# A change to a kernel

A Trainium2 kernel in raw Bass. Each change is traced through the code before it is run; then its result is given, and at the end why.

## The inputs

From the reference program:

~~~python
kernel_name = 'mk_decoder_preln_d1_seqx_r4_d7a339'
~~~

The reference program's inputs, by name, type and shape:

~~~text
x: float32 [8, 256, 512]
ctx_2048: float32 [8, 256, 512]
L0_attn_q_w: float32 [512, 512]
L0_attn_q_b: float32 [512]
L0_attn_k_w: float32 [512, 512]
L0_attn_k_b: float32 [512]
L0_attn_v_w: float32 [512, 512]
L0_attn_v_b: float32 [512]
L0_attn_o_w: float32 [512, 512]
L0_attn_o_b: float32 [512]
L0_xattn_ssm_kernel: float32 [32, 512]
L0_xattn_D: float32 [32]
L0_ffn_gate_weight: float32 [16, 512]
L0_ffn_expert_bias: float32 [16]
L0_ffn_gate_proj: float32 [16, 256, 512]
L0_ffn_up_proj: float32 [16, 256, 512]
L0_ffn_down_proj: float32 [16, 512, 256]
L0_ffn_shared_gate: float32 [256, 512]
L0_ffn_shared_up: float32 [256, 512]
L0_ffn_shared_down: float32 [512, 256]
~~~

## The kernel

This version passes the check below. Parts that the changes do not touch are left out, as marked.

~~~python
from contextlib import ExitStack
import numpy as np
import concourse.bass as bass
from concourse import mybir
F32 = mybir.dt.float32
F32R = mybir.dt.float32r
I32 = mybir.dt.int32
U32 = mybir.dt.uint32
ALU = mybir.AluOpType
ACT = mybir.ActivationFunctionType
AX_X = mybir.AxisListType.X
AX_XY = mybir.AxisListType.XY
P = 128
B, S, D = 8, 256, 512
NT = B * S // P
TPB = S // P
DC = D // P
HEADS, HD = 16, 32
CH, CD = 32, 8
NPAIR = CD * (CD + 1) // 2
GPD = P // HD
NE, I_FF = 16, 256
# ... lines 23 to 30 left out
LN_EPS = 1e-5
# ... lines 32 to 37 left out
def decoder_program(nc, x, ctx2, qwT, kwT, vwT, owT, q_b, k_b, v_b, o_b, ssm, dskip, gateT, ebias,
                    gu_w, dn_w, c_ident, c_block, c_head, c_lt4, c_tri, c_free, c_slotk,
                    c_tok, out):
    with ExitStack() as ctx:
# ... lines 42 to 49 left out
        kpad_d = nc.dram_tensor("kpad_d", (CH, KPAD + 1), F32).ap()
        xs_d = nc.dram_tensor("xs_d", (B * S + SLOT, D + NE), F32).ap()
        PS = ctx.enter_context(nc.psum_tensor("PS", [P, 8, 512], F32))
        X = sb("X", [P, NT, D])
        ident = sb("ident", [P, P])
        nhalf = sb("nhalf", [P, TPB])
# ... lines 56 to 65 left out
        QY, QYr = sb_twice("QY", [P, DC, B, S])
        wstage = QY[:].rearrange("p c b s -> p (c b s)").rearrange("p (w c n) -> p w c n", w=4, c=DC)
# ... lines 68 to 75 left out
        ob = sb1("ob", [P, D])
        block = sb1("block", [P, P])
        headm = sb1("headm", [P, GPD])
        stt = [sb1(f"bn_stat{i}", [P, TPB, 6]) for i in range(2)]
        mv = [sb1(f"mean_var{i}", [P, TPB, 2]) for i in range(2)]
        ve = [sb1(f"var_eps{i}", [P, TPB]) for i in range(2)]
        rs = [sb1(f"rstd{i}", [P, TPB]) for i in range(2)]
        xn = [sb1(f"xn{i}", [P, TPB, D]) for i in range(2)]
# ... lines 84 to 98 left out
        xo = xn[1]
        kpad = prod[0][:].rearrange("p c b n -> p (c b n)")[0:CH, 0:KPAD + 1]
        dsk = sb1("dsk", [CH, 1])
# ... lines 102 to 112 left out
        bn = [sem(f"ln{i}_bn") for i in range(2)]
        mvs = [sem(f"ln{i}_mv") for i in range(2)]
        ves = [sem(f"ln{i}_ve") for i in range(2)]
        rss = [sem(f"ln{i}_rstd") for i in range(2)]
        xns = [sem(f"ln{i}_xn") for i in range(2)]
        trs = [sem(f"ln{i}_transposed") for i in range(2)]
        xT_hi, xT_lo = sem("xT_hi"), sem("xT_lo")
        nqb_done, km_done = sem("nqb_done"), sem("km_done")
        q_ps, q_neg, q_act, qp_done = sem("q_ps"), sem("q_neg"), sem("q_act"), sem("qp_done")
        k_ps, kt_done, k_act, kp_done = sem("k_ps"), sem("kt_done"), sem("k_act"), sem("kp_done")
        v_ps, v_done = sem("v_ps"), sem("v_done")
        kv_ps, kv_done = sem("kv_ps"), sem("kv_done")
        att_ps, dn_done, rd_done, at_done = sem("att_ps"), sem("dn_done"), sem("rd_done"), sem("at_done")
# ... lines 126 to 133 stand in the diff
        def wait_apart(eng, semaphore, value):
            if eng.engine not in passed:
                passed[eng.engine] = sem(f"passed_{len(passed)}")
            eng.wait_ge(semaphore, value)
            eng.sem_inc(passed[eng.engine], 1)
        def load_toeplitz(sp, h, k):
            sp.dma_start(Tz[k][:], bass.AP(tensor=kpad_d.tensor, offset=h * (KPAD + 1), ap=[[1, P], [1, D]])
                         ).then_inc(tz_in[k], 16)
        def load_context(sp, h, k):
            sp.dma_start(C2[k][:], ctx2[h].rearrange("p c b j -> p (c b) j")).then_inc(c2_in[k], 16)
        def products(pool, i, k):
            pool.wait_ge(c2_in[k], 16 * (i + 1))
# ... lines 146 to 149 left out
            nc.gpsimd.tensor_tensor(o[:, :, 0:4 * CD].rearrange("p a (s j) -> p a s j", s=4),
                                    a[:, :, 0:CD].unsqueeze(2).broadcast_to([P, LB, 4, CD]), shifted,
                                    ALU.mult).then_inc(prod_done[k], 1)
            nc.gpsimd.tensor_tensor(o[:, :, 4 * CD:], a[:, :, 0:4], a[:, :, 4:8], ALU.mult).then_inc(prod_done[k], 1)
# ... lines 154 to 157 left out
        def convolve(pe, i, k, chunks=range(DC)):
            pe.wait_ge(prod_done[k], 2 * (i + 1))
            pe.wait_ge(tz_in[k], 16 * (i + 1))
            pe.wait_ge(y_read[k], 2 * i)
            for c in chunks:
                for m in range(c + 1):
                    mm = pe.matmul(PS[:, DC * k + c].rearrange("p (b n) -> p b n", n=YGAP)[:, :, 0:NPAIR],
                                   Tz[k][:, (c - m) * P:(c - m + 1) * P], prod[k][:, m], start=(m == 0), stop=(m == c))
                mm.then_inc(conv_ps[k], 1)
        @block_.sync
        def _(sp):
            def load_x(a, b, i):
                sp.dma_start(X[:, TPB * a:TPB * b], x[a:b].rearrange("b (t p) n -> p (b t) n", p=P)).then_inc(x_in[i], 16)
# ... lines 171 to 179 left out
            sp.dma_start(ob[:], bcast_rows(o_b)).then_inc(consts_in, 16)
# ... lines 181 to 196 left out
            load_context(sp, 2, 0)
            sp.wait_ge(prod_done[1], 2)
            load_context(sp, 3, 1)
            sp.wait_ge(conv_ps[0], DC)
            load_toeplitz(sp, 2, 0)
            sp.wait_ge(prod_done[0], 4)
            load_context(sp, 4, 0)
            sp.wait_ge(conv_ps[1], DC)
            load_toeplitz(sp, 3, 1)
        def rstd(pool, ln, b):
            wait_apart(pool, mvs[ln], TPB * (b + 1))
# ... lines 208 to 213 stand in the diff
            nc.gpsimd.memset(nhalf[:], -0.5).then_inc(memsets, 1)
            nc.gpsimd.memset(v1[:, :, :, P:P + 1], 1.0).then_inc(memsets, 1)
            pool.wait_ge(memsets, 3)
            rstd(pool, 0, 0)
            pool.wait_ge(w_hi, 2)
            nc.gpsimd.tensor_tensor(WL[:, 1], wstage[:, 1], WH[:, 1].bitcast(F32), ALU.subtract).then_inc(ko_lo, 1)
            rstd(pool, 0, 1)
            pool.wait_ge(w_hi, 4)
            nc.gpsimd.tensor_tensor(WL[:, 3], wstage[:, 3], WH[:, 3].bitcast(F32), ALU.subtract).then_inc(ko_lo, 1)
            pool.wait_ge(ssm_in, 32)
            nc.gpsimd.tensor_tensor(kpad[:, P - 1:P], kpad[:, P - 1:P], dsk[:], ALU.add).then_inc(kpad_done, 1)
            wait_apart(pool, kpad_out, 16)
            products(pool, 0, 0)
            with pool.Fori(1, B - 1) as b:
                rstd(pool, 0, b + 1)
                rstd(pool, 1, b - 1)
            pool.wait_ge(qp_done, B)
# ... lines 231 to 237 stand in the diff
                act.wait_ge(w_in[i], 16)
                act.activation(WH[:, i], wstage[:, i], ACT.Copy).then_inc(w_hi, 1)
            def x_hi(b):
                for t in range(TPB):
                    act.wait_ge(trs[0], TPB * b + t + 1)
                    act.activation(xTh[:, :, t * P:(t + 1) * P], PS[:, 6 + t].rearrange("p (c n) -> p c n", c=DC),
                                   ACT.Copy).then_inc(xT_hi, 1)
            def q_evac(b):
                for c in range(DC):
                    act.wait_ge(q_ps, DC * b + 2 * (c // 2) + 2)
                    ps = PS[:, 4 + c // 2, (c % 2) * S:(c % 2 + 1) * S]
                    act.activation(qE[:, c], ps, ACT.Relu, scale=-1.0, bias=nqb[:, c:c + 1]).then_inc(q_neg, 1)
                    act.activation(qR[:, c], ps, ACT.Relu, bias=qb[:, c:c + 1]).then_inc(q_act, 1)
                act.wait_ge(q_neg, DC * (b + 1))
                act.activation(qE[:], qE[:], ACT.Exp, scale=-1.0).then_inc(q_act, 1)
            def k_evac(b):
                for t in range(TPB):
                    act.wait_ge(km_done, TPB * b + t + 1)
                    act.activation(kE[:, t], kE[:, t], ACT.Exp).then_inc(k_act, 1)
            def a_hi(b):
                for t in range(TPB):
# ... lines 259 to 266 stand in the diff
            def step(b, first=False, last=False):
                q_evac(b)
                if not (isinstance(b, int) and b < 2):
                    qy_evac(b - 2)
                k_evac(b)
                if not first:
                    a_hi(b - 1)
                if not last:
                    x_hi(b + 1)
            split_hi(0)
            x_hi(0)
            for i in range(1, 4):
                split_hi(i)
            act.wait_ge(nqb_done, 1)
            step(0, first=True)
            step(1)
            with act.Fori(2, B - 1) as b:
                step(b)
# ... lines 285 to 291 stand in the diff
                for t in range(TPB):
                    if ln == 0:
                        i = b if isinstance(b, int) and b < 2 else 2
                        wait_apart(dve, x_in[i], 32 if i == 0 else 16)
                    else:
                        wait_apart(dve, x1_done, TPB * b + t + 1)
                    dve.bn_stats(stt[ln][:, t], X[:, TPB * b + t]).then_inc(bn[ln], 1)
                    wait_apart(dve, bn[ln], TPB * b + t + 1)
                    dve.bn_aggr(mv[ln][:, t], stt[ln][:, t]).then_inc(mvs[ln], 1)
            def ln_norm(ln, b):
                dve.wait_ge(rss[ln], b + 1)
                dve.wait_ge(trs[ln], TPB * b)
                for t in range(TPB):
                    dve.tensor_scalar(xn[ln][:, t], X[:, TPB * b + t], mv[ln][:, t, 0:1], rs[ln][:, t:t + 1],
                                      ALU.subtract, ALU.mult).then_inc(xns[ln], 1)
            def x_lo(b):
                for t in range(TPB):
                    dve.wait_ge(xT_hi, TPB * b + t + 1)
                    dve.tensor_tensor(xTl[:, :, t * P:(t + 1) * P], PS[:, 6 + t].rearrange("p (c n) -> p c n", c=DC),
                                      xTh[:, :, t * P:(t + 1) * P].bitcast(F32), ALU.subtract).then_inc(xT_lo, 1)
            def qp(b):
                dve.wait_ge(q_act, (DC + 1) * (b + 1))
                dve.tensor_tensor(qpT[:], qE[:], qR[:], ALU.add).then_inc(qp_done, 1)
            def k_bias(b):
                for t in range(TPB):
                    dve.wait_ge(k_ps, TPB * b + t + 1)
                    dve.tensor_tensor(kt[:, t], PS[:, t], kb[:], ALU.add).then_inc(kt_done, 1)
# ... lines 319 to 321 left out
            def k_phi(b):
                for t in range(TPB):
                    dve.wait_ge(k_act, TPB * b + t + 1)
                    dve.scalar_tensor_tensor(out=kp[:, t], in0=kt[:, t], scalar=0.0, in1=kE[:, t], op0=ALU.max,
                                             op1=ALU.add).then_inc(kp_done, 1)
            def v_bias(b):
                for t in range(TPB):
                    dve.wait_ge(v_ps, TPB * b + t + 1)
                    dve.tensor_tensor(v1[:, t, :, 0:P], PS[:, 2 + t].rearrange("p (c n) -> p c n", c=DC),
                                      vb[:].rearrange("p (c n) -> p c n", c=DC), ALU.add).then_inc(v_done, 1)
            def kv_mask(b):
                dve.wait_ge(kv_ps, b + 1)
                for h in range(2):
                    ps = PS[:, 4 + h, 0:2 * (P + 1)].rearrange("p (c n) -> p c n", c=2)
                    dve.tensor_tensor(KV[:, 2 * h:2 * h + 2, 0:P], ps[:, :, 0:P],
                                      block[:].unsqueeze(1).broadcast_to([P, 2, P]), ALU.mult).then_inc(kv_done, 1)
                    dve.tensor_tensor(KV[:, 2 * h:2 * h + 2, P:], ps[:, :, P:P + 1].broadcast_to([P, 2, GPD]),
                                      headm[:].unsqueeze(1).broadcast_to([P, 2, GPD]), ALU.mult).then_inc(kv_done, 1)
            def att_norm(b):
                dve.wait_ge(att_ps, TPB * (b + 1))
                dve.tensor_scalar(dn[:].rearrange("p (k c h) -> p k c h", k=2 * TPB, c=2),
                                  PS[:, 0:2 * TPB, 0:2 * (P + GPD)].rearrange("p k (c n) -> p k c n", c=2)[:, :, :, P:],
                                  ATT_EPS, None, ALU.add).then_inc(dn_done, 1)
# ... lines 345 to 347 left out
                for k in range(2 * TPB):
                    half = at[:].rearrange("p t (k n) -> p (t k) n", k=2)[:, k]
                    dve.tensor_tensor(half.rearrange("p (c h n) -> p c h n", c=2, n=HD),
# ... lines 351 to 353 left out
                                      .broadcast_to([P, 2, GPD, HD]), ALU.mult).then_inc(at_done, 1)
            def a_lo(b):
                for t in range(TPB):
                    dve.wait_ge(aT_hi, TPB * b + t + 1)
                    dve.tensor_tensor(aTl[:, :, t * P:(t + 1) * P], PS[:, 6 + t].rearrange("p (c n) -> p c n", c=DC),
                                      aTh[:, :, t * P:(t + 1) * P].bitcast(F32), ALU.subtract).then_inc(aT_lo, 1)
            def x_add(b):
                for t in range(TPB):
                    dve.wait_ge(o_ps, TPB * b + t + 1)
                    dve.tensor_tensor(xo[:, t], PS[:, 6 + t], ob[:], ALU.add).then_inc(xo_done, 1)
                for t in range(TPB):
                    dve.wait_ge(xo_done, TPB * b + t + 1)
                    dve.tensor_tensor(X[:, TPB * b + t], X[:, TPB * b + t], xo[:, t], ALU.add).then_inc(x1_done, 1)
            def step(b, first=False, last=False):
                if not first:
                    att_norm(b - 1)
                if not last:
                    ln_stats(0, b + 1)
                qp(b)
                if not last:
                    ln_norm(0, b + 1)
# ... lines 375 to 379 left out
                if not first:
                    x_add(b - 1)
# ... lines 382 to 384 left out
                if not first:
                    ln_stats(1, b - 1)
                    if last:
                        att_norm(b)
                    ln_norm(1, b - 1)
            ln_stats(0, 0)
            ln_norm(0, 0)
            def w_lo_part(i):
                dve.wait_ge(w_hi, i + 1)
                dve.tensor_tensor(WL[:, i], wstage[:, i], WH[:, i].bitcast(F32), ALU.subtract).then_inc(w_lo, 1)
            w_lo_part(0)
            x_lo(0)
            dve.wait_ge(consts_in, 16 * 6)
            dve.tensor_scalar(nqb[:], qb[:], -1.0, None, ALU.mult).then_inc(nqb_done, 1)
            w_lo_part(2)
            dve.wait_ge(memsets, 3)
            step(0, first=True)
            step(1)
            with dve.Fori(2, B - 1) as b:
# ... lines 404 to 412 stand in the diff
                for t in tiles:
                    for c in range(DC):
                        last = pe.transpose(PS[:, banks + t, c * P:(c + 1) * P], src[:, t, c * P:(c + 1) * P], ident[:])
                    last.then_inc(done, 1)
            def t1(b):
                pe.wait_ge(xns[0], TPB * (b + 1))
                if not (isinstance(b, int) and b <= 1):
                    pe.wait_ge(xo_done, TPB * (b - 1))
                transpose_tiles(xn[0], 6, trs[0])
            def qproj(b):
                pe.wait_ge(xT_hi, TPB * (b + 1))
# ... lines 424 to 439 left out
            def att_t(b, last=False):
                pe.wait_ge(at_done, 2 * TPB * (b + 1))
                if last:
                    pe.wait_ge(qy_done, TPB * (b - 1))
                    pe.wait_ge(xo_done, TPB * b)
                else:
                    pe.wait_ge(qy_done, TPB * b)
                transpose_tiles(at, 6, aT_ps)
            def oproj(b):
                pe.wait_ge(aT_hi, TPB * (b + 1))
                pe.wait_ge(aT_lo, TPB * (b + 1))
                token_proj(3, aTh, aTl, 6, o_ps)
# ... lines 452 to 468 left out
            def t2(b):
                pe.wait_ge(xns[1], TPB * (b + 1))
                pe.wait_ge(xo_done, TPB * (b + 1))
                pe.wait_ge(xT_lo, TPB * (b + 3) if not isinstance(b, int) else TPB * min(b + 3, B))
                transpose_tiles(xn[1], 6, trs[1])
            def step(b, first=False, last=False):
                qproj(b)
                if not (isinstance(b, int) and b < 2):
# ... lines 477 to 493 left out
            pe.wait_ge(w_hi, 1)
            pe.wait_ge(w_lo, 1)
            step(0, first=True)
            step(1)
            with pe.Fori(2, B - 1) as b:
                step(b)
            step(B - 1, last=True)
            att_t(B - 1, last=True)
            convolve(pe, 0, 0)
            pe.wait_ge(xns[1], TPB * (B - 1))
            pe.wait_ge(kv_done, 4 * B)
# ... lines 505 to 520 stand in the diff
        wl = sb("wl", [P, DC + IC, D], F32R)
        shared_in = sem("shared_in")
        gw = sb("gw", [P, DC, NE])
        gw_hl = sb("gw_hl", [P, DC, 2, NE], F32R)
        zrow = sb("zrow", [P, D + NE])
        gw_in, zero_out = sem("gw_in"), sem("zero_out")
        fixed_hi, fixed_lo = sem("fixed_hi"), sem("fixed_lo")
        def gu_part(w, c):
            return w[:, 2 * c:2 * c + 2].rearrange("p a n -> p (a n)")
        def gu_block(w, c, d):
            return gu_part(w, c).rearrange("p (d n) -> p d n", d=DC)[:, d]
        def gu_row(w, d):
            return w[:, 0:DC].rearrange("p a n -> p (a n)").rearrange("p (c d n) -> p c d n", c=IC, d=DC)[:, :, d]
        st2 = ExitStack()
        def sb2(name, shape, dt=F32):
            return st2.enter_context(nc.sbuf_tensor(name, shape, dt))
        Q2 = [sb2(f"Q2{k}", [P, LB, 2 * CD]) for k in range(2)]
        Y = [sb2(f"Y{k}", [P, LB, 3, YROW]) for k in range(2)]
        term = [sb2(f"term{k}", [P, CD // 2, LB, CD, 2]) for k in range(2)]
        q2_done, term_behind, reduced = sem("q2_done"), sem("term_behind"), sem("reduced")
# ... lines 541 to 547 stand in the diff
                    sp.wait_ge(prod_done[1], 2 * (i + 1))
                    load_context(sp, 2 * i + 3, 1)
                    sp.wait_ge(conv_ps[0], DC * (i + 1))
                    load_toeplitz(sp, 2 * i + 2, 0)
                    if not last:
                        sp.wait_ge(prod_done[0], 2 * (i + 2))
                        load_context(sp, 2 * i + 4, 0)
                    sp.wait_ge(conv_ps[1], DC * (i + 1))
                    load_toeplitz(sp, 2 * i + 3, 1)
                next_heads(1)
                sp.dma_start(gw[:], gateT.rearrange("(c p) n -> p c n", p=P)).then_inc(gw_in, 16)
                sp.dma_start(ws[:, 0:DC].rearrange("p a n -> p (a n)"), gu_w[NE].rearrange("p c n -> p (c n)")
                             ).then_inc(shared_in, 16)
                next_heads(2)
                sp.dma_start(ws[:, DC:], dn_w[NE]).then_inc(shared_in, 16)
                sp.wait_ge(memsets, 4)
                for t in range(SLOT_T):
                    rows = slice(B * S + t * P, B * S + (t + 1) * P)
                    sp.dma_start(xs_d[rows], zrow[:]).then_inc(zero_out, 16)
                    next_heads(3 + t)
                    sp.dma_start(out[rows], zrow[:, 0:D]).then_inc(zero_out, 16)
                with sp.Fori(3 + SLOT_T, CH // 2 - 2) as i:
                    next_heads(i)
# ... lines 571 to 581 stand in the diff
                                            ).then_inc(fixed_lo, 1)
                pool.wait_ge(fixed_hi, 3)
                nc.gpsimd.tensor_tensor(gw_hl[:, :, 1], gw[:], gw_hl[:, :, 0].bitcast(F32), ALU.subtract).then_inc(fixed_lo, 1)
                products(pool, CH // 2 - 1, 1)
                shared_lo(0, 3)
                shared_lo(3, DC + IC)
            @block_.scalar
# ... lines 589 to 595 stand in the diff
                                       ACT.Copy).then_inc(q2_done, 1)
                        act.wait_ge(conv_ps[k], DC * (i + 1))
                        rows = y_psum(k)[:, :, CD:4 * CD].rearrange("p a (s j) -> p a s j", s=3)
                        act.activation(Y[k][:, :, :, WRAP:], rows, ACT.Copy).then_inc(y_rows[k], 1)
                        act.activation(Y[k][:, :, :, 0:WRAP], rows[:, :, :, CD - WRAP:], ACT.Copy).then_inc(y_rows[k], 1)
                for i in range(4):
                    pair_of_heads(i)
                act.wait_ge(gw_in, 16)
                act.activation(gw_hl[:, :, 0], gw[:], ACT.Copy).then_inc(fixed_hi, 1)
                act.wait_ge(shared_in, 32)
                act.activation(wh[:, 0:DC], ws[:, 0:DC], ACT.Copy).then_inc(fixed_hi, 1)
                pair_of_heads(4)
                act.activation(wh[:, DC:], ws[:, DC:], ACT.Copy).then_inc(fixed_hi, 1)
                with act.Fori(5, CH // 2) as i:
                    pair_of_heads(i)
            @block_.vector
            def _(dve):
                def shifted_by(ap, offset, dims):
                    return bass.AP(tensor=ap.tensor, offset=ap.offset + offset, ap=[ap.ap[0], ap.ap[1]] + dims)
                def terms_ahead(i, k):
                    dve.wait_ge(q2_done, 2 * i + k + 1)
                    dve.wait_ge(y_rows[k], 2 * (i + 1))
                    if not (isinstance(i, int) and i == 0):
                        wait_apart(dve, reduced, 2 * i + k - 1)
                    y, q = y_psum(k), Q2[k][:]
                    t = term[k][:].rearrange("p s a j u -> p a s j u")
                    dve.tensor_tensor(t[:, :, :, :, 0], y[:, :, 0:4 * CD].rearrange("p a (s j) -> p a s j", s=4),
                                      shifted_by(q, 0, [[1, 4], [1, CD]]), ALU.mult).then_inc(y_read[k], 1)
                    half = y[:, :, 4 * CD:NPAIR]
                    dve.tensor_tensor(t[:, :, 3, :, 1].rearrange("p a (t j) -> p a t j", t=2),
                                      half.unsqueeze(2).broadcast_to([P, LB, 2, 4]),
                                      q[:, :, 4:12].rearrange("p a (t j) -> p a t j", t=2), ALU.mult).then_inc(y_read[k], 1)
                def terms_behind(i, k):
                    y, q = Y[k][:].rearrange("p a s n -> p a (s n)"), Q2[k][:]
                    t = term[k][:].rearrange("p s a j u -> p a s j u")
                    dve.tensor_tensor(t[:, :, 0:3, :, 1], shifted_by(y, WRAP - 1, [[YROW - 1, 3], [1, CD]]),
                                      shifted_by(q, CD - 1, [[-1, 3], [1, CD]]), ALU.mult).then_inc(term_behind, 1)
                def reduce(i, k):
                    dve.wait_ge(y_read[k], 2 * (i + 1))
                    wait_apart(dve, term_behind, 2 * i + k + 1)
                    dve.tensor_reduce(QYh[:, :, bass.ds((2 * i + k) * CD, CD)], term[k][:].rearrange("p s a j u -> p a j s u"),
                                      AX_XY, ALU.add).then_inc(reduced, 1)
# ... lines 638 to 644 left out
                with dve.Fori(1, CH // 2) as i:
                    head(i, 0, before=(i - 1, 1))
                    head(i, 1, before=(i, 0))
                reduce(CH // 2 - 1, 1)
            @block_.tensor
            def _(pe):
                with pe.Fori(1, CH // 2) as i:
                    for k in range(2):
                        convolve(pe, i, k)
# ... lines 654 to 664 left out
        def y_shared(g):
            return in_halves(y01, QY, g, 0)
        xTh5, xTl5 = xT(0, 1), xT(1, 1)
        yo = in_halves(y01, QY, 2, 1)
# ... lines 669 to 742 left out
        NPART = IC + 1
        def all_rows_out(eng):
            for k in range(NX):
                wait_apart(eng, xs_out[k], 16 * len(range(k, NT, NX)))
        def bank_chunks(bank):
            return PS[:, bank].rearrange("p (c n) -> p c n", c=DC)
        def tile_columns(i):
            return slice((i % SLOT_T) * P, (i % SLOT_T + 1) * P)
        def expert_part(w, part):
            return gu_part(w, part) if part < IC else w[:, DC:].rearrange("p c n -> p (c n)")
        def expert_of(eng, slot):
# ... lines 754 to 762 stand in the diff
                for i in range(NT):
                    sp.wait_ge(xn3_done, i + 1)
                    sp.dma_start(xs_d[i * P:(i + 1) * P, 0:D], xn3[i % NX]).then_inc(xs_out[i % NX], 16)
                sp.wait_ge(we_done, 1)
                sp.dma_start(xs_d[0:B * S].rearrange("(t p) n -> p t n", p=P)[:, :, D:], WE[:]).then_inc(we_out, 16)
                def load_part(e, part):
                    if part < IC:
                        src = gu_w[bass.ds(e, 1), :, part].rearrange("o p n -> p (o n)")
                    else:
                        src = dn_w[bass.ds(e, 1)].rearrange("o p c n -> p (o c n)")
                    sp.dma_start(expert_part(ws, part), src).then_inc(w_in5[part], 16)
                def store_group(g):
                    for i in range(SLOT_T * g, SLOT_T * (g + 1)):
                        sp.wait_ge(x3_done, i + 1)
                        sp.dma_start(out[i * P:(i + 1) * P], X[:, i]).then_inc(x3_out, 16)
# ... lines 778 to 801 left out
                with sp.Fori(2, NFULL - 1) as s:
                    next_slot(s)
                with sp.Fori(NFULL - 1, NSLOT - 1) as s:
# ... lines 805 to 807 left out
            @block_.gpsimd
            def _(pool):
                def rstd3(i):
                    k = i % 4
                    wait_apart(pool, mv3s, i + 1)
                    nc.gpsimd.tensor_scalar(ve3[k][:], mv3[k][:, 1:2], LN_EPS, None, ALU.add).then_inc(ve3s, 1)
                    pool.wait_ge(ve3s, i + 1)
                    nc.gpsimd.tensor_tensor(rs3[k][:], ve3[k][:], nhalf[:, 0:1], ALU.pow).then_inc(rs3s, 1)
                    wait_apart(pool, rs3s, i + 1)
                    nc.gpsimd.tensor_scalar(nb3[k][:], mv3[k][:, 0:1], rs3[k][:], -1.0, ALU.mult, ALU.mult).then_inc(nb3s, 1)
                def hidden(g, c):
                    wait_apart(pool, up5, IC * g + c + 1)
                    nc.gpsimd.tensor_tensor(hh5[c][:], hh5[c][:], sg5[c][:], ALU.mult).then_inc(hh_done5, 1)
                def hid_lo(g, c):
                    wait_apart(pool, h_hi5, IC * g + c + 1)
                    nc.gpsimd.tensor_tensor(hTl5[:, c], hh5[c][:], hTh5[:, c].bitcast(F32), ALU.subtract).then_inc(h_lo5, 1)
# ... lines 824 to 836 left out
                    nc.gpsimd.tensor_copy(WPOS[:, bass.ds(SLOT_T * s, SLOT_T)].unsqueeze(2), xg[:, :, bass.ds(e + D, 1)]
                                          ).then_inc(wpos_done, 1)
                def scatters(s, first=False):
                    if not first:
                        wait_apart(pool, add_out, 16 * SLOT_T * s)
                    nc.gpsimd.tensor_copy(idy[:], IDX[:, bass.ds(SLOT_T * s, SLOT_T)]).then_inc(idy_done, 1)
                    wait_apart(pool, idy_done, s + 1)
                    for t in range(SLOT_T):
                        wait_apart(pool, yo_done, SLOT_T * (s + NG) + t + 1)
                        nc.gpsimd.indirect_dma_start(out=out, out_offset=bass.IndirectOffsetOnAxis(ap=idy[:, t:t + 1], axis=0),
                                                     in_=yo[:, t], in_offset=None, compute_op=ALU.add).then_inc(add_out, 16)
                def body(s):
# ... lines 849 to 854 stand in the diff
                for g in range(NG - 1):
                    for c in range(IC):
                        hidden(g, c)
                        hid_lo(g, c)
                hidden(NG - 1, 0)
                wait_apart(pool, idx_ready, 1)
                all_rows_out(pool)
                wait_apart(pool, we_out, 16)
                wait_apart(pool, zero_out, 32 * SLOT_T)
                wait_apart(pool, es_done, 2)
                gathers(0, first=True)
                hid_lo(NG - 1, 0)
# ... lines 867 to 875 left out
                with pool.Fori(2, NFULL - 1) as s:
                    body(s)
                with pool.Fori(NFULL - 1, NSLOT - 1) as s:
# ... lines 879 to 884 left out
            @block_.scalar
            def _(act):
                def norm(i):
# ... lines 888 to 892 left out
                    act.activation(xn3[i % NX], X[:, i], ACT.Identity, scale=rs3[k][:], bias=nb3[k][:]).then_inc(xn3_done, 1)
                def x3_hi(i):
                    act.wait_ge(t4_ps, i + 1)
                    act.activation(xT(i // SLOT_T, 0)[:, :, tile_columns(i)], bank_chunks(6 + i % 2), ACT.Copy).then_inc(xT_hi, 1)
# ... lines 897 to 899 left out
                def up(g, c):
                    if g > 0:
                        wait_apart(act, h_lo5, IC * (g - 1) + c + 1)
                    act.activation(hh5[c][:], PS[:, 2 * c + 1], ACT.Copy).then_inc(up5, 1)
                def hid_hi(n, c):
                    act.wait_ge(hh_done5, IC * n + c + 1)
                    act.activation(hTh5[:, c], hh5[c][:], ACT.Copy).then_inc(h_hi5, 1)
                def y_shared_out(g, t):
                    act.wait_ge(y_ps5, SLOT_T * g + t + 1)
                    act.activation(y_shared(g)[:, t], PS[:, 6 + t % 2], ACT.Copy).then_inc(yo_done, 1)
                def w_hi(s, part):
                    wait_apart(act, w_in5[part], 16 * (s + 1))
                    act.activation(expert_part(wh, part), expert_part(ws, part), ACT.Copy).then_inc(w_hi5, 1)
                def x_hi(s, d):
                    act.wait_ge(xT_ps5, DC * s + d + 1)
                    act.activation(xTh5[:, d], PS[:, 4 + d % 2], ACT.Copy).then_inc(xT_hi5, 1)
                def y_out(s, t, first=False):
# ... lines 917 to 920 left out
                    act.activation(yo[:, t], PS[:, 6 + t % 2], ACT.Copy, scale=WPOS[:, bass.ds(SLOT_T * s + t, 1)]
# ... lines 922 to 929 left out
                def body(s, final=False):
                    second = isinstance(s, int) and s == 1
# ... lines 932 to 969 left out
                body(1)
                with act.Fori(2, NFULL - 1) as s:
                    body(s)
                with act.Fori(NFULL - 1, NSLOT - 1) as s:
                    with act.If(s < last):
                        body(s)
                body(last, final=True)
                silu(last + NG, 1)
                hid_hi(last + NG, 1)
                for t in range(SLOT_T):
                    y_out(last, t)
# ... lines 981 to 986 stand in the diff
                        mm = pe.transpose(PS[:, 4 + i % 2, c * P:(c + 1) * P], QY[:, c, i // TPB, (i % TPB) * P:(i % TPB + 1) * P],
                                          ident[:])
                    mm.then_inc(t3_ps, 1)
                def t4(i):
                    pe.wait_ge(xn3_done, i + 1)
                    if i >= 2:
                        pe.wait_ge(xT_lo, i - 1)
                    for c in range(DC):
                        mm = pe.transpose(PS[:, 6 + i % 2, c * P:(c + 1) * P], xn3[i % NX][:, c * P:(c + 1) * P], ident[:])
                    mm.then_inc(t4_ps, 1)
                def router(i):
# ... lines 998 to 1043 left out
                def x_transposed(s, d):
                    if d == 0:
                        pe.wait_ge(xg_in, 16 * SLOT_T * (s + 1))
                    if not (isinstance(s, int) and s == 0 and d < 2):
# ... lines 1048 to 1058 left out
                def body(s, final=False):
                    for d in range(DC):
                        slot_gate_up(s, 0, d)
                    if not (isinstance(s, int) and s == 0):
# ... lines 1063 to 1102 left out
                with pe.Fori(2, NFULL - 1) as s:
                    body(s)
                with pe.Fori(NFULL - 1, NSLOT - 1) as s:
# ... lines 1106 to 1111 left out
            @block_.vector
            def _(dve):
                def x2(i):
                    dve.wait_ge(t3_ps, i + 1)
                    dve.tensor_tensor(X[:, i], X[:, i], PS[:, 4 + i % 2], ALU.add).then_inc(x2_done, 1)
                    wait_apart(dve, x2_done, i + 1)
                    dve.bn_stats(bst3[i % 4][:], X[:, i]).then_inc(bn3, 1)
# ... lines 1119 to 1121 left out
                    dve.bn_aggr(mv3[i % 4][:], bst3[i % 4][:]).then_inc(mv3s, 1)
                def x3_lo(i):
                    dve.wait_ge(xT_hi, i + 1)
                    dve.tensor_tensor(xT(i // SLOT_T, 1)[:, :, tile_columns(i)], bank_chunks(6 + i % 2),
                                      xT(i // SLOT_T, 0)[:, :, tile_columns(i)].bitcast(F32), ALU.subtract).then_inc(xT_lo, 1)
# ... lines 1127 to 1144 left out
                def reduce(o, a):
                    link(dve.tensor_reduce(o, a, AX_X, ALU.add))
                dve.wait_ge(rt_ps, NT)
                dve.tensor_reduce(LG[:], PS[:, 3].rearrange("p (t a e) -> p t e a", t=NT, a=2), AX_X, ALU.add).then_inc(lg_done, 1)
                dve.wait_ge(r_in, 16 * 6)
                dve.wait_ge(score_done, 1)
                tt(BI[:], SC[:], eb[:].unsqueeze(1).broadcast_to([P, NT, NE]), ALU.add)
# ... lines 1152 to 1158 left out
                tt(GS[:], g_a[:], g_b[:], ALU.add)
# ... lines 1160 to 1164 left out
                tt(g_eq[:].rearrange("p t g h -> p t (g h)"), g_eq[:].rearrange("p t g h -> p t (g h)"),
                   lt4[:].rearrange("p g h -> p (g h)").unsqueeze(1).broadcast_to([P, NT, 16]), ALU.mult)
                tt(g_gt[:], g_gt[:], g_eq[:], ALU.add)
                reduce(g_a[:], g_gt[:].rearrange("p t g h -> p (t g) h"))
                link(dve.tensor_scalar(g_b[:], g_a[:], 1.5, None, ALU.is_lt))
                link(dve.tensor_scalar(g_c[:], g_b[:], BIG, -BIG, ALU.mult, ALU.add))
                mquad = MB[:].rearrange("p t (g k) -> p (t g) k", k=4)
                tt(mquad, quad, g_b[:].unsqueeze(2).broadcast_to([P, NT * 4, 4]), ALU.mult)
                tt(mquad, mquad, g_c[:].unsqueeze(2).broadcast_to([P, NT * 4, 4]), ALU.add)
# ... lines 1174 to 1185 left out
                tt(OT[:, :, 0:2], OH[:, :, 0:2], OH[:, :, 2:4], ALU.add)
                dve.tensor_tensor(SEL[:], OT[:, :, 0], OT[:, :, 1], ALU.add).then_inc(sel_done, 1)
                dve.wait_ge(sel_done, 1)
                tt(SM[:], SC[:], SEL[:], ALU.mult)
                reduce(dsum[:], SM[:])
                link(dve.tensor_scalar(dsum[:], dsum[:], 1e-20, None, ALU.add))
                link(dve.reciprocal(drec[:], dsum[:]))
                dve.scalar_tensor_tensor(out=WE[:], in0=SM[:], scalar=2.5, in1=drec[:].unsqueeze(2).broadcast_to([P, NT, NE]),
                                         op0=ALU.mult, op1=ALU.mult).then_inc(we_done, 1)
# ... lines 1195 to 1197 left out
                while k < NT:
                    nxt = acc[n % 2]
                    post(dve.tensor_copy(nxt[:, 0:k], cur[:, 0:k]))
                    tt(nxt[:, k:], cur[:, k:], cur[:, 0:NT - k], ALU.add)
# ... lines 1202 to 1205 left out
                tt_post(POS[:], cur[:], TOT[:], ALU.subtract)
                cur, k, n = NS, 1, 0
                while k < NE:
                    nxt = se[n % 2]
                    post(dve.tensor_copy(nxt[:, 0:k], cur[:, 0:k]))
                    tt(nxt[:, k:], cur[:, k:], cur[:, 0:NE - k], ALU.add)
                    cur, k, n = nxt, 2 * k, n + 1
                ends = cur
                tt(base[:], ends[:], NS[:], ALU.subtract)
                link(dve.tensor_scalar(base[:], base[:], float(SLOT), None, ALU.mult))
                tt(POS[:], POS[:], base[:].unsqueeze(1).broadcast_to([P, NT, NE]), ALU.add)
                tt(POS[:].rearrange("p t e -> p (t e)"), POS[:].rearrange("p t e -> p (t e)"), PS[:, 4, 0:NT * NE], ALU.add)
                tt(OT, OH, POS[:].unsqueeze(2).broadcast_to([P, NT, TOPK, NE]), ALU.mult)
# ... lines 1219 to 1224 left out
                tt_post(TOKV[:], tok[:, 0:NT].unsqueeze(2).broadcast_to([P, NT, TOPK]), LOW[:], ALU.subtract)
                link(dve.tensor_scalar(LOWI[:], DI[:], P - 1, None, ALU.bitwise_and))
                link(dve.tensor_copy(LOW[:], LOWI[:]))
                def one_hots(t):
# ... lines 1229 to 1233 left out
                    for r in range(TOPK):
                        dve.tensor_scalar(colhot[p][:, r], free[:, 0:NCOL], HIF[:, t, r:r + 1], TOKV[:, t, r:r + 1],
                                          ALU.is_equal, ALU.mult).then_inc(col_hot, 1)
# ... lines 1237 to 1242 left out
                link(dve.tensor_scalar(LAST[:], ends[:, NE - 1:NE], -1.0, None, ALU.add))
                dve.tensor_scalar(MORE[:], LAST[:], -float(NFULL - 1), None, ALU.add).then_inc(es_done, 1)
# ... lines 1245 to 1247 left out
                dve.tensor_tensor(IDX[:].rearrange("p (s t) -> p s t", t=SLOT_T), PS[:, 5, 0:NCOL].rearrange("p (s t) -> p s t", t=SLOT_T),
                                  tok[:, NT:].unsqueeze(1).broadcast_to([P, NSLOT, SLOT_T]), ALU.add).then_inc(idx_ready, 1)
                def w_lo(s, part):
                    dve.wait_ge(w_hi5, NPART * s + part + 1)
                    dve.tensor_tensor(expert_part(wl, part), expert_part(ws, part), expert_part(wh, part).bitcast(F32),
                                      ALU.subtract).then_inc(w_lo5, 1)
                def x_lo(s, d):
                    dve.wait_ge(xT_hi5, DC * s + d + 1)
                    dve.tensor_tensor(xTl5[:, d], PS[:, 4 + d % 2], xTh5[:, d].bitcast(F32), ALU.subtract).then_inc(xT_lo5, 1)
                def hidden(s, c):
                    wait_apart(dve, h_lo5, IC * (s + NG) + c - 1)
                    dve.wait_ge(silu5, IC * (s + NG) + c + 1)
                    dve.tensor_tensor(hh5[c][:], PS[:, 2 * c + 1], sg5[c][:], ALU.mult).then_inc(hh_done5, 1)
                def hid_lo(s, c):
                    dve.wait_ge(h_hi5, IC * (s + NG) + c + 1)
                    dve.tensor_tensor(hTl5[:, c], hh5[c][:], hTh5[:, c].bitcast(F32), ALU.subtract).then_inc(h_lo5, 1)
                def add_shared(g):
                    for t in range(SLOT_T):
                        wait_apart(dve, yo_done, SLOT_T * g + t + 1)
                        dve.tensor_tensor(X[:, SLOT_T * g + t], X[:, SLOT_T * g + t], y_shared(g)[:, t], ALU.add).then_inc(x3_done, 1)
# ... lines 1268 to 1289 left out
                hidden(0, 0)
                hid_lo(0, 0)
                w_lo(0, 2)
                w_lo(1, 0)
                for d in range(DC):
                    x_lo(1, d)
                body(1, added=NG - 1)
                with dve.Fori(2, NFULL - 1) as s:
                    body(s)
                with dve.Fori(NFULL - 1, NSLOT - 1) as s:
                    with dve.If(s < last):
                        body(s)
# ... lines 1302 to 1307 stand in the diff
def lay_out(x, ctx_2048, L0_attn_q_w, L0_attn_q_b, L0_attn_k_w, L0_attn_k_b, L0_attn_v_w, L0_attn_v_b,
            L0_attn_o_w, L0_attn_o_b, L0_xattn_ssm_kernel, L0_xattn_D, L0_ffn_gate_weight, L0_ffn_expert_bias,
            L0_ffn_gate_proj, L0_ffn_up_proj, L0_ffn_down_proj, L0_ffn_shared_gate, L0_ffn_shared_up,
            L0_ffn_shared_down):
    f = np.ascontiguousarray
    c = np.asarray(ctx_2048).reshape(B, CH, CD, DC, P)[..., ::-1].transpose(1, 4, 3, 0, 2)
    c = np.concatenate([c, c], axis=-1)
    g = np.concatenate([np.asarray(L0_ffn_gate_proj), np.asarray(L0_ffn_shared_gate)[None]])
    u = np.concatenate([np.asarray(L0_ffn_up_proj), np.asarray(L0_ffn_shared_up)[None]])
    d = np.concatenate([np.asarray(L0_ffn_down_proj), np.asarray(L0_ffn_shared_down)[None]])
    gu = np.stack([g, u], axis=1).reshape(NE + 1, 2, IC, P, DC, P).transpose(0, 5, 2, 4, 1, 3)
    gu = gu.reshape(NE + 1, P, IC, DC * 2 * P)
# ... lines 1320 to 1327 left out
        np.eye(P, dtype=np.float32),
# ... lines 1329 to 1351 left out
~~~

## The check

Each version is built for the chip and then run in the instruction-level simulator with its race detector on. The run must end, and the outputs must be finite and agree with the reference within bounds. A version can fail by a data race, a semaphore race, a deadlock, NaN or inf, wrong values, a read of memory that it has not written, or a refusal by the build. The simulator fills memory that was never written with NaN and refuses most reads of bytes that still belong to an earlier tile.

## Change 1, to the kernel above

~~~diff
--- before.py
+++ after.py
@@ -126,8 +126,8 @@
         aT_ps, aT_hi, aT_lo = sem("aT_ps"), sem("aT_hi"), sem("aT_lo")
         o_ps, xo_done, x1_done = sem("o_ps"), sem("xo_done"), sem("x1_done")
         qy_done = sem("qy_done")
-        block1 = nc.Block()
-        block_ = block1.__enter__()
+        whole = nc.Block()
+        block_ = whole.__enter__()
         def bcast_rows(v):
             return bass.AP(tensor=v.tensor, offset=0, ap=[[0, P], [1, D]])
         passed = {}
@@ -208,6 +208,11 @@
             nc.gpsimd.tensor_scalar(ve[ln][:], mv[ln][:, :, 1], LN_EPS, None, ALU.add).then_inc(ves[ln], 1)
             pool.wait_ge(ves[ln], b + 1)
             nc.gpsimd.tensor_tensor(rs[ln][:], ve[ln][:], nhalf[:], ALU.pow).then_inc(rss[ln], 1)
+        def rstd_last(pool, t):
+            wait_apart(pool, mvs[1], TPB * (B - 1) + t + 1)
+            nc.gpsimd.tensor_scalar(ve[1][:, t:t + 1], mv[1][:, t:t + 1, 1], LN_EPS, None, ALU.add).then_inc(ves[1], 1)
+            pool.wait_ge(ves[1], B + t)
+            nc.gpsimd.tensor_tensor(rs[1][:, t:t + 1], ve[1][:, t:t + 1], nhalf[:, 0:1], ALU.pow).then_inc(rss[1], 1)
         @block_.gpsimd
         def _(pool):
             nc.gpsimd.memset(kpad[:], 0.0).then_inc(memsets, 1)
@@ -231,7 +236,8 @@
             products(pool, 0, 1)
             rstd(pool, 1, B - 2)
             products(pool, 1, 0)
-            rstd(pool, 1, B - 1)
+            for t in range(TPB):
+                rstd_last(pool, t)
         @block_.scalar
         def _(act):
             def split_hi(i):
@@ -259,8 +265,8 @@
                     act.wait_ge(aT_ps, TPB * b + t + 1)
                     act.activation(aTh[:, :, t * P:(t + 1) * P], PS[:, 6 + t].rearrange("p (c n) -> p c n", c=DC),
                                    ACT.Copy).then_inc(aT_hi, 1)
-            def qy_evac(b, banks=(6, 7)):
-                for t in range(TPB):
+            def qy_evac(b, banks=(6, 7), tiles=range(TPB)):
+                for t in tiles:
                     wait_apart(act, trs[1], TPB * b + t + 1)
                     act.activation(QY[:, :, b, t * P:(t + 1) * P], PS[:, banks[t]].rearrange("p (c n) -> p c n", c=DC),
                                    ACT.Copy).then_inc(qy_done, 1)
@@ -285,7 +291,7 @@
             step(B - 1, last=True)
             a_hi(B - 1)
             qy_evac(B - 2, banks=(4, 5))
-            qy_evac(B - 1, banks=(7, 7))
+            qy_evac(B - 1, tiles=(0,))
         @block_.vector
         def _(dve):
             def ln_stats(ln, b):
@@ -404,9 +410,21 @@
                 step(b)
             step(B - 1, last=True)
             a_lo(B - 1)
-            x_add(B - 1)
-            ln_stats(1, B - 1)
-            ln_norm(1, B - 1)
+            for t in range(TPB):
+                dve.tensor_tensor(X[:, TPB * (B - 1) + t], X[:, TPB * (B - 1) + t], ob[:], ALU.add).then_inc(xo_done, 1)
+            for t in range(TPB):
+                i = TPB * (B - 1) + t
+                dve.wait_ge(xo_done, i + 1)
+                dve.wait_ge(o_ps, i + 1)
+                dve.tensor_tensor(X[:, i], X[:, i], PS[:, 6 + t], ALU.add).then_inc(x1_done, 1)
+                wait_apart(dve, x1_done, i + 1)
+                dve.bn_stats(stt[1][:, t], X[:, i]).then_inc(bn[1], 1)
+                wait_apart(dve, bn[1], i + 1)
+                dve.bn_aggr(mv[1][:, t], stt[1][:, t]).then_inc(mvs[1], 1)
+                dve.wait_ge(rss[1], B + t)
+                dve.wait_ge(trs[1], TPB * (B - 1))
+                dve.tensor_scalar(xn[1][:, t], X[:, i], mv[1][:, t, 0:1], rs[1][:, t:t + 1],
+                                  ALU.subtract, ALU.mult).then_inc(xns[1], 1)
         @block_.tensor
         def _(pe):
             def transpose_tiles(src, banks, done, tiles=range(TPB)):
@@ -505,16 +523,13 @@
             transpose_tiles(xn[1], 4, trs[1])
             oproj(B - 1)
             pe.wait_ge(qy_done, TPB * (B - 1))
-            pe.wait_ge(xo_done, TPB * (B - 1) + 1)
-            convolve(pe, 0, 1, range(DC - 1))
-            pe.wait_ge(xns[1], TPB * B)
-            pe.wait_ge(xo_done, TPB * B)
-            transpose_tiles(xn[1], 7, trs[1], tiles=(0,))
-            pe.wait_ge(qy_done, TPB * (B - 1) + 1)
-            transpose_tiles(xn[1], 6, trs[1], tiles=(1,))
-            pe.wait_ge(qy_done, TPB * B)
-            convolve(pe, 0, 1, (DC - 1,))
-        block1.__exit__(None, None, None)
+            convolve(pe, 0, 1, (0, 1))
+            for t in range(TPB):
+                pe.wait_ge(xns[1], TPB * (B - 1) + t + 1)
+                pe.wait_ge(x1_done, TPB * (B - 1) + t + 1)
+                transpose_tiles(xn[1], 6, trs[1], tiles=(t,))
+                pe.wait_ge(qy_done, TPB * (B - 1) + t + 1)
+                convolve(pe, 0, 1, (2 + t,))
         st1.close()
         ws = sb("ws", [P, DC + IC, D])
         wh = sb("wh", [P, DC + IC, D], F32R)
@@ -541,7 +556,7 @@
         QYh = QY[:].rearrange("p c b s -> p (c b) s")
         def y_psum(k):
             return PS[:, DC * k:DC * (k + 1)].rearrange("p c (b n) -> p (c b) n", n=YGAP)
-        with nc.Block() as block_:
+        if True:
             @block_.sync
             def _(sp):
                 def next_heads(i, last=False):
@@ -571,11 +586,12 @@
                 next_heads(CH // 2 - 2, last=True)
             @block_.gpsimd
             def _(pool):
-                nc.gpsimd.memset(zrow[:], 0.0).then_inc(memsets, 1)
                 def pair_of_heads(i):
                     products(pool, i, 1)
                     products(pool, i + 1, 0)
-                with pool.Fori(1, CH // 2 - 1) as i:
+                pair_of_heads(1)
+                nc.gpsimd.memset(zrow[:], 0.0).then_inc(memsets, 1)
+                with pool.Fori(2, CH // 2 - 1) as i:
                     pair_of_heads(i)
                 def shared_lo(a, b):
                     nc.gpsimd.tensor_tensor(wl[:, a:b], ws[:, a:b], wh[:, a:b].bitcast(F32), ALU.subtract
@@ -589,7 +605,13 @@
             def _(act):
                 def pair_of_heads(i):
                     for k in range(2):
-                        if not (isinstance(i, int) and i == 0):
+                        if isinstance(i, int) and i == 0 and k == 1:
+                            wait_apart(act, trs[1], TPB * B)
+                            act.activation(QY[:, :, B - 1, P:], PS[:, 7].rearrange("p (c n) -> p c n", c=DC),
+                                           ACT.Copy).then_inc(qy_done, 1)
+                        if isinstance(i, int) and i == 0:
+                            wait_apart(act, qy_done, TPB * (B - 1) + k + 1)
+                        else:
                             wait_apart(act, term_behind, 2 * i + k - 1)
                         act.activation(Q2[k][:].rearrange("p a (t j) -> p a t j", t=2),
                                        QYh[:, :, bass.ds((2 * i + k) * CD, CD)].unsqueeze(2).broadcast_to([P, LB, 2, CD]),
@@ -754,9 +776,10 @@
             return eng.value_load(ES[0:1, bass.ds(slot, 1)], min_val=0, max_val=NE - 1)
         def last_slot(eng):
             return eng.value_load(MORE[0:1, 0:1], min_val=0, max_val=NSLOT - NFULL) + (NFULL - 1)
-        with nc.Block() as block_:
+        if True:
             @block_.sync
             def _(sp):
+                sp.wait_ge(reduced, CH)
                 sp.dma_start(eb[:], bass.AP(tensor=ebias.tensor, offset=0, ap=[[0, P], [1, NE]])).then_inc(r_in, 16)
                 for dst, src in ((lt4, c_lt4), (tri, c_tri), (free, c_free), (slotk, c_slotk), (tok, c_tok)):
                     sp.dma_start(dst[:], src).then_inc(r_in, 16)
@@ -849,6 +872,7 @@
                     weights(s)
                     gathers(s + 1)
                     scatters(s - 1)
+                wait_apart(pool, reduced, CH)
                 nc.gpsimd.memset(ones[:], 1.0).then_inc(memsets, 1)
                 for i in range(NT):
                     rstd3(i)
@@ -981,6 +1005,8 @@
             @block_.tensor
             def _(pe):
                 def t3(i):
+                    if i == 0:
+                        pe.wait_ge(reduced, CH)
                     if i >= 2:
                         pe.wait_ge(x2_done, i - 1)
                     for c in range(DC):
@@ -1302,6 +1328,7 @@
                 body(last, final=True)
                 hidden(last, 1)
                 hid_lo(last, 1)
+        whole.__exit__(None, None, None)
 _NAMES = ["x", "ctx2", "qwT", "kwT", "vwT", "owT", "q_b", "k_b", "v_b", "o_b", "ssm", "dskip", "gateT", "ebias",
           "gu_w", "dn_w", "c_ident", "c_block", "c_head", "c_lt4", "c_tri", "c_free", "c_slotk",
           "c_tok"]
~~~

### Trace

1. Hunks in order.
 - `block1` becomes `whole`, left open to the end; both later `with nc.Block()` become `if True:`.
 - `rstd_last` is new: pool, `ve[1]`, `rs[1]`, `mvs[1]`, `ves[1]`, `rss[1]`, per tile.
 - `qy_evac` takes `tiles`; the last call evacuates only tile 0, from bank 6.
 - The DVE tail adds `ob` into X first, then `PS[:, 6 + t]`, then norms tile by tile.
 - The PE tail: convolve chunks 0,1, then per tile transpose, wait, chunk 2+t.
 - The `zrow` memset moves behind `pair_of_heads(1)`.
 - ACT `pair_of_heads(0)` evacuates tile 1 from bank 7.
 - Phase 3 gets `reduced >= CH` waits on sync, pool and PE.

2. Counts of `rstd_last`. B=8, TPB=2. After `rstd(pool, 1, 6)`, `ves[1]` and `rss[1]` are 7. At t=0 the wait is `mvs[1] >= 15`, ves goes to 8, the wait `B + t` is 8, rss goes to 8. At t=1: 16, 9, 9, 9. DVE waits `rss[1], B + t` = 8, then 9. Both match. All operands are SBUF [P,1] slices and the `mv[1][:, t:t + 1, 1]` slice is also [P,1].

3. DVE tail. X tiles 14 and 15 get `ob`, raising `xo_done` from 14 to 16. Does anyone misread the early 16? PE waits in `att_t(last)` ask `TPB * b` = 14; `t1` and `t2` precede on PE and ask for at most 14. The old waits for 15 and 16 are gone, replaced by `x1_done` 15 and 16, which DVE raises when it has read bank 6+t. DVE waits `xo_done >= i + 1` before rereading X and `o_ps >= i + 1` before reading the bank. The sum is only reassociated. The xn write waits `trs[1] >= 14`, so the B-2 transposes have read it.

4. PE tail and banks. `convolve(pe, 0, 1, (0, 1))` writes banks 4,5 after `qy_done >= 14`, ACT's evacuation of B-2 from (4,5). t=0: `xns[1] >= 15`, `x1_done >= 15`, transpose to bank 6, `trs[1]`=15; wait `qy_done >= 15`, chunk 2 into bank 6. t=1: 16 and 16, transpose to bank 7, `qy_done >= 16`, chunk 3 into bank 7. `conv_ps[1]` reaches 4. Other engines at those times use another bank, so no collision of the sort the Trainium skill's PSUM page describes arises.

5. Can PE and ACT lock? PE needs `qy_done` 16 from `pair_of_heads(0)` at k=1. ACT at k=0 waits `qy_done >= 15` (its own), `conv_ps[0] >= 4` (long done), writes Y[0], then at k=1 waits `trs[1] >= 16`, which PE raises first. ACT waits for `conv_ps[1] >= 4` only after raising `qy_done` to 16. Pool: `products(pool, 1, 0)` stands before `rstd_last`; its data come from sync after `prod_done[0]` 2, and any guard on prod[0] is `convolve(0,0)`, ahead of the tail on PE. No cycle is visible; lines 146 to 149 are left out.

6. Early Q2[0]: does it read unfinished QY? Head 0 reads columns 0..7 of each batch; tile 0 holds columns 0..127 and `qy_done` 15 covers it. Tile 1 columns are first used by head 16. `reduce(0,0)` writes columns 0..7, disjoint from ACT's write at `P:`.

7. Reused memory without a barrier is the main question. ws, wh, wl take 36864 bytes, gw 256, gw_hl 512, zrow 2112: 39744. Q2 adds 2 x 2048, Y about 2 x 4224 (rows of 11, if WRAP is 3), term 2 x 8192, ending near 68.7 KB. At `qy_done` 15 the st1 data still live are xn[1] tile 1, stt[1], mv[1], ve[1], rs[1]. Early writers are Q2[0], Y[0] on ACT and term[0] on DVE, at offsets roughly 39.7 to 60.5 KB. The positions of WH and WL (32 KB each) are in left-out lines. With them first, the live small buffers lie above 64 KB; with them behind xn, the live ones lie below about 16 KB. In both layouts the early writes fall on WH or WL, whose last reader `oproj(B - 1)` is ordered through `o_ps`, xns and trs 15. A different layout cannot be excluded.

8. Other reuse. Q2[1], Y[1] follow `trs[1] >= 16`, hence every xn read. zrow: the memset follows `products(pool, 2, 0)`, whose context and prod dependencies reach past phase 1 if its hidden wait is on `conv_ps[0] >= 8`. `gw` and `ws` DMAs follow `next_heads(1)`, which waits `conv_ps[1] >= DC * 2` = 8, behind the whole PE tail. `memsets` 4 is still the zrow increment, before anything sync must supply past `next_heads(2)`. The pool loop covers 1, then 2..14, with `products(pool, 15, 1)` after it: 16 per side.

9. Phase 2 to 3. `reduced` totals 32 = CH. When met, all term, Y, Q2, PSUM and QY accesses are over, since each reduce follows y_read, q2_done and the convolutions. Sync writes its constants after it; PE `t3(0)` writes bank 4 after it. Is ACT or DVE unguarded? DVE is the incrementer and `x2` waits `t3_ps`. ACT `norm` needs pool's scale and bias, and pool waits `reduced`; its exact waits are left out.

10. Pool's `shared_lo` calls come after `products(pool, 15, 1)`, so `reduced` does not cover them. PE's first shared use of wl follows `xn3_done`, from ACT after nb3s, from pool after both calls in its own stream: each Q7 core finishes its share before the next instruction, so completion of nb3 covers wl. gw_hl low is before `products(15,1)`, covered by conv. The ws overwrite by `load_part` needs an expert id from ES, after `we_done`, later still.

11. Semaphore names `xT_hi` and `xT_lo` reach 16 in phase 1, while phase 3 waits `xT_hi >= i + 1`. The barriers never changed counts in printed lines, so a rebinding must lie in lines 669 to 742. It survives the merge if engine functions are traced when decorated; the code's order of defining helpers fits that but does not prove it. Decorating one engine repeatedly in one block is likewise a builder question.

12. Weighing. Counts, banks and wait cycles close. The riskiest new access is ACT's write of Q2[0] and Y[0] over st1 memory while tile 1 is still being normed; it is closed by the `trs[1] >= 15` wait in `qy_evac(B - 1, tiles=(0,))` together with the layout sum. The residue is a race at hidden phase-3 first instructions or at hidden layout. The forecast is a pass, with a data race as the likeliest alternative.

Verdict before the run: it passes the check (chance of passing: 77 in 100).

### Result

The version passed the check. It also gave the right result on a Trainium2 chip.

## Why change 1 passed

A near version failed with a data race:

~~~text
RaceCondition: Single-core race (core 0)
READ(QY) without proper synchronization with prior op WRITE(QY) which is Activation instruction #139, but this READ is only synchronized with Activation instructions through #138.
Prior Instruction I-353 : ACT Activation out=[dt.float32@QY_set+1792:[[8192, 128], [2048, 4], [1, 128]]] in=[dt.float32@PS_set+3072:[[4096, 128], [1, 512]], 0, 1, 0] func=ActivationFunctionType.Copy  update:S[qy_done]++1
Current Instruction I-1696 : ACT Activation out=[dt.float32@Q20_set:[[512, 128], [1, 512]]] in=[dt.float32@QY_set:[[8192, 128], [256, 32], [0, 2], [1, 8]], 0, 1, 0] func=ActivationFunctionType.Copy  update:S[q2_done]++1
~~~

From that version to this one:

~~~diff
--- before.py
+++ after.py
@@ -610,5 +610,7 @@
                             act.activation(QY[:, :, B - 1, P:], PS[:, 7].rearrange("p (c n) -> p c n", c=DC),
                                            ACT.Copy).then_inc(qy_done, 1)
-                        if not (isinstance(i, int) and i == 0):
+                        if isinstance(i, int) and i == 0:
+                            wait_apart(act, qy_done, TPB * (B - 1) + k + 1)
+                        else:
                             wait_apart(act, term_behind, 2 * i + k - 1)
                         act.activation(Q2[k][:].rearrange("p a (t j) -> p a t j", t=2),
~~~

With the block boundary gone, nothing but explicit waits stands between ACT's last copies into `QY` and ACT's first reads of it as `QYh`. The easiest place to break is `pair_of_heads(0)`: the Q2 activation reads columns `bass.ds((2 * i + k) * CD, CD)` of every batch, batch B-1 included. `qy_evac(B - 1, tiles=(0,))` writes columns 0 to 127 of that batch on the same engine shortly before, raising `qy_done` to 15. For i=0 the line `wait_apart(act, qy_done, TPB * (B - 1) + k + 1)` waits for 15 at k=0 and 16 at k=1, so the write has completed before the read.

The near version has no wait there for i=0. Its message pairs a write at `QY_set+1792` over 128 columns, which is 7*256, batch 7 tile 0, with a Q2 read of columns 0 to 7 in 32 rows; both are ACT instructions. Program order on one engine did not count as order for the checker. The rule comes from the message; the Trainium skill's VectorE page measures a stale same-engine read there and one for a ScalarE accumulator output used as the next `scale`, but not this exact pair.

At the second removed boundary, between phases 2 and 3, the printed guards are the `reduced` waits of CH=32, two reduces for each of 16 pairs; they do not guard the first boundary.

The trace in hindsight. The forecast was right. Step 6 decided it: `qy_done` 15 covers tile 0 before head 0 is read, the very wait the near version lacks. Step 12 ranks another access first, the Q2 and Y writes over freed memory, and joins it to a layout sum.

Step 9 says that PE `t3(0)` writes bank 4 after `reduced` is met, and the printed `pe.wait_ge(reduced, CH)` under `if i == 0:` bears it out.

Steps 5, 7, 8, 9 and 11 rested on left-out lines: products' guards, the WH and WL positions, phase-3 first waits, and the `xT_hi` rebinding. The result settles that none of these trips the check, and that the builder accepts several functions per engine in one block.

To carry over. When a block boundary between phases is removed, list every buffer that the last instructions before it write and the first after it read or write, or that the last before it read and the first after it write, and every PSUM bank and quadrant that two engines access on its two sides, even if both only read, reused memory and the pairs on one engine included, and find for each, two matmuls aside unless different row tiles write one PSUM bank and quadrant, the wait or explicit drain that covers the earlier access's completion.
